# Paired lane-list loads, and a denser schedule of single-row fetches on the sync queue

A Trainium2 kernel in raw Bass, reviewed for correctness before it was run.

## The reference

~~~python
import numpy as np
import jax
import jax.numpy as jnp
def _softmax(x, axis=-1):
    return jax.nn.softmax(x, axis=axis)
def _gelu(x):
    return jax.nn.gelu(x, approximate=True)
def _silu(x):
    return jax.nn.silu(x)
def _sigmoid(x):
    return jax.nn.sigmoid(x)
def _layernorm(x, axis=-1, eps=1e-05):
    m = jnp.mean(x, axis=axis, keepdims=True)
    v = jnp.var(x, axis=axis, keepdims=True)
    return (x - m) / jnp.sqrt(v + eps)
def _scatter_add(tgt, idx, src, axis=0):
    return tgt.at[idx].add(src)
def _segment_sum(src, seg, n):
    return jax.ops.segment_sum(src, seg, n)
kernel_name = 'mk_gnn_resnorm_d1_gnn_r8_8cd8c2'
def setup_inputs(seed: int=0):
    np.random.seed(seed)
    _w = jnp.asarray
    def _rec_inputs():
        import jax
        import jax.numpy as jnp
        _gk = jax.random.key(seed)
        x = -0.000202 + 1 * jax.random.normal(jax.random.fold_in(_gk, 1), (6250, 128), jnp.float32)
        _s = jax.random.randint(jax.random.fold_in(_gk, 2), (100000,), 0, 6250, jnp.int32)
        _d = jax.random.randint(jax.random.fold_in(_gk, 3), (100000,), 0, 6250, jnp.int32)
        _loop = jnp.arange(6250, dtype=jnp.int32)
        src = jnp.concatenate([_s, _d, _loop])
        dst = jnp.concatenate([_d, _s, _loop])
        _o = jnp.argsort(dst, stable=True)
        src = src[_o]
        dst = dst[_o]
        edge_attr_128 = -6.47781e-05 + 0.999943 * jax.random.normal(jax.random.fold_in(_gk, 11), (206250, 128), jnp.float32)
        return (x, src, dst, edge_attr_128)
    x, src, dst, edge_attr_128 = _rec_inputs()
    def _L0_gnn_setup():
        import jax, jax.numpy as jnp
        import numpy as np
        N_NODES = 6250
        N_EDGES = 200000
        F = 128
        UNITS = 128
        def leaky_relu2(x):
            return jnp.where(x > 0, x, 0.2 * x)
        def glorot(key, shape):
            lim = np.sqrt(6.0 / (shape[0] + shape[1]))
            return jax.random.uniform(key, shape, jnp.float32, -lim, lim)
        key = jax.random.key(seed)
        ks = jax.random.split(key, 8)
        node = jax.random.normal(ks[0], (N_NODES, F), jnp.float32)
        edge = jax.random.normal(ks[1], (N_EDGES, F), jnp.float32)
        edge_index = jax.random.randint(ks[2], (N_EDGES, 2), 0, N_NODES, jnp.int64)
        W_lin = glorot(ks[3], (F, UNITS))
        b_lin = jnp.zeros((UNITS,), jnp.float32)
        W_att = glorot(ks[4], (2 * F, UNITS))
        b_att = jnp.zeros((UNITS,), jnp.float32)
        w_alpha = glorot(ks[5], (UNITS, 1))
        return {'node': node, 'edge': edge, 'edge_index': edge_index, 'W_lin': W_lin, 'b_lin': b_lin, 'W_att': W_att, 'b_att': b_att, 'w_alpha': w_alpha}
    _L0_gnn_all = _L0_gnn_setup()
    _L0_gnn_in = {k: v for k, v in _L0_gnn_all.items() if k in ('W_lin', 'b_lin', 'W_att', 'b_att', 'w_alpha')}
    del _L0_gnn_all
    return {'x': x, 'src': src, 'dst': dst, 'edge_attr_128': edge_attr_128, 'L0_gnn_W_lin': _L0_gnn_in['W_lin'], 'L0_gnn_b_lin': _L0_gnn_in['b_lin'], 'L0_gnn_W_att': _L0_gnn_in['W_att'], 'L0_gnn_b_att': _L0_gnn_in['b_att'], 'L0_gnn_w_alpha': _L0_gnn_in['w_alpha']}
def reference(x, src, dst, edge_attr_128, L0_gnn_W_lin, L0_gnn_b_lin, L0_gnn_W_att, L0_gnn_b_att, L0_gnn_w_alpha):
    import jax
    import jax.numpy as jnp
    def _L0_gnn_ref(node, edge, edge_index, W_lin, b_lin, W_att, b_att, w_alpha):
        import jax, jax.numpy as jnp
        import numpy as np
        N_NODES = 6250
        N_EDGES = 200000
        F = 128
        UNITS = 128
        def leaky_relu2(x):
            return jnp.where(x > 0, x, 0.2 * x)
        def glorot(key, shape):
            lim = np.sqrt(6.0 / (shape[0] + shape[1]))
            return jax.random.uniform(key, shape, jnp.float32, -lim, lim)
        recv = edge_index[:, 0]
        send = edge_index[:, 1]
        n_in = node[recv]
        n_out = node[send]
        wn_out = n_out @ W_lin + b_lin
        e_ij = leaky_relu2(jnp.concatenate([n_in, n_out], axis=-1) @ W_att + b_att)
        a_ij = (e_ij @ w_alpha)[:, 0]
        seg_max = jax.ops.segment_max(a_ij, recv, num_segments=N_NODES)
        seg_max = jnp.where(jnp.isfinite(seg_max), seg_max, 0.0)
        a_exp = jnp.exp(a_ij - seg_max[recv])
        denom = jax.ops.segment_sum(a_exp, recv, num_segments=N_NODES)
        alpha = a_exp / jnp.maximum(denom[recv], 1e-12)
        n_i = jax.ops.segment_sum(alpha[:, None] * wn_out, recv, num_segments=N_NODES)
        return jax.nn.elu(n_i)
    edge_index_t = jnp.stack([src, dst], axis=1)
    x = _layernorm(x + _L0_gnn_ref(x, edge_attr_128, edge_index_t, L0_gnn_W_lin, L0_gnn_b_lin, L0_gnn_W_att, L0_gnn_b_att, L0_gnn_w_alpha), axis=-1)
    return x
_drawn_inputs = setup_inputs
def setup_inputs(seed=0):
    import zlib
    import numpy as np
    out = dict(_drawn_inputs(seed))
    spreads = {'L0_gnn_b_lin': (0.0, 0.1), 'L0_gnn_b_att': (0.0, 0.8)}
    factors = {}
    for name, (base, spread) in spreads.items():
        noise = np.random.default_rng([zlib.crc32(name.encode()), seed]).standard_normal(out[name].shape)
        drawn = base * np.exp(spread * noise) if base else spread * noise
        out[name] = jnp.asarray(drawn.astype(out[name].dtype))
    for name, factor in factors.items():
        out[name] = (out[name] * factor).astype(out[name].dtype)
    return out
~~~

## The kernel before

This version passed the check below.

Parts that the change does not touch are left out, as marked.

~~~python
from contextlib import ExitStack
import concourse.bass as bass
from concourse import mybir
F32 = mybir.dt.float32
BF16 = mybir.dt.bfloat16
I32 = mybir.dt.int32
ALU = mybir.AluOpType
ACT = mybir.ActivationFunctionType
AX_X = mybir.AxisListType.X
P = 128
BIG = float(2.0 ** 100)
LOW = float(2.0 ** 90)
EPS = 1e-5
SLOPE = 0.2
def gnn_kernel(nc, x, src, dst, w_lin, b_lin, w_att, b_att, w_alpha, out):
    N, F = x.shape
    E = src.shape[0]
    NB = -(-N // P)
    TAIL = N - (NB - 1) * P
    C = 4
    CHUNK = C * P
    PER = 4
    UNIT = P
    U = 8
    R = 2 * F + 1
    ONES = 2 * F
    W = 512
    PIECE = W // 2
    LOCAL = W.bit_length() - 1
    PHASES = LOCAL + P.bit_length() - 1
    UNIT_BITS = UNIT.bit_length() - 1
    PAD_PLACES = NB * (UNIT - 1)
    PROWS = -(-PAD_PLACES // W)
    PC = PROWS * W // P
    PAD_ROW = NB * P
    SENDER_BITS = 13
    BLOCK_BITS = SENDER_BITS + UNIT_BITS
    MARK = 1 << 30
    OPEN = 3
    SETS = OPEN + 1
    WINDOWS = W * P // UNIT
    HALVES = 2
    LEFT = HALVES * (NB - 1)
    KEPT = WINDOWS - LEFT
    NO = KEPT // PER
    LEFT_ROWS = LEFT * UNIT // W
    FULL_ROWS = P - LEFT_ROWS
    FROM = [0] + [W * P + n * FULL_ROWS * W for n in range(OPEN)]
    E_L = E - FROM[OPEN]
    ROWS_L, REST_L = E_L // W, E_L % W
    LEFT_AT = [None] + [FULL_ROWS] * (OPEN - 1) + [ROWS_L + 1]
    PADS_FROM = LEFT_AT[OPEN] + LEFT_ROWS
    NL = -(-((E_L + LEFT * UNIT + PAD_PLACES) // UNIT) // PER)
    NCHS = [NO] * OPEN + [NL]
    BEGIN = [NO * s for s in range(SETS)]
    NCH = sum(NCHS)
    EACH_LEFT = LEFT * UNIT // P
    assert F == P and KEPT == NO * PER and LEFT * UNIT == LEFT_ROWS * W and NO <= P and NB <= 50
    assert 0 < REST_L and PADS_FROM % 2 == 1 and 64 < PADS_FROM < 96 and PADS_FROM + PROWS <= P
    assert PAD_ROW % P == 0 and PAD_ROW + P <= 1 << SENDER_BITS and W == CHUNK
    def phases_of(s):
        return PHASES if s == OPEN else PHASES - HALVES.bit_length() + 1
    def runs_of(s):
        return 2 * (phases_of(s) - LOCAL)
    def phase_of(run):
        return LOCAL + (run + 1) // 2
    def stages_of(s, run):
        stages = LOCAL if run % 2 == 0 else (run + 1) // 2
        if run == runs_of(s) - 1:
            stages += LOCAL - UNIT_BITS
        return stages
    starts_in, ends_in, now = [], [], 0
    for run in range(runs_of(OPEN)):
        starts_in.append(now)
        now = (now + (LOCAL * (LOCAL + 1) // 2 if run == 0 else stages_of(OPEN, run))) % 2
        ends_in.append(now)
        now = 1 - now
    PAD_AT = ends_in[0]
    SORTED = [(starts_in[runs_of(s) - 1] + stages_of(s, runs_of(s) - 1)) % 2 for s in range(SETS)]
    PREPARING = 3
    COUNTING = 11
    PADDING = 10
    GAP = 1
    LANE_RING = 4
    ROWS_EACH = 8
    ROW_CHUNKS = -(-UNIT // ROWS_EACH)
    RING_S = 2
    COUNTS_S = 4
    def run_ends_of(s):
        step = PREPARING + LOCAL * (LOCAL - 1) // 4 + (COUNTING + PADDING if s == OPEN else 0)
        ends = []
        for run in range(runs_of(s)):
            step += -(-stages_of(s, run) // 2)
            ends.append(step - 1)
            step += GAP
        return ends
    run_ends = [None] + [run_ends_of(s) for s in range(1, SETS)]
    SORT_FROM, SORTED_AT = [None, 1], [None]
    for s in range(1, SETS):
        SORTED_AT.append(SORT_FROM[s] + run_ends[s][-1])
        SORT_FROM.append(SORTED_AT[s] + 14)
    turn_at = {SORT_FROM[s] + run_ends[s][run] + 1: (s, run) for s in range(1, SETS) for run in range(runs_of(s) - 1)}
    rows_at = {SORTED_AT[s] + 1: s for s in range(1, SETS)}
    windows_at = {SORTED_AT[s] + 2: s for s in range(1, OPEN)}
    order_at = {SORTED_AT[s] + 3: s for s in range(1, OPEN)}
    places_at = {SORTED_AT[s] + 4 + n: (s, n) for s in range(1, OPEN) for n in (0, 1)}
    edges_at = {SORTED_AT[s] + 12: s + 1 for s in range(1, OPEN)}
    scatter_at = {SORTED_AT[s] + 14: s for s in range(1, OPEN)}
    read_at = {SORTED_AT[s] + 18: s for s in range(1, OPEN)}
    left_at = {SORT_FROM[s] + 6: s for s in range(1, SETS)}
# ... lines 111 to 115 left out
    EMPTY_AT = SORTED_AT[OPEN - 1] + 3
    PADS_AT = SORT_FROM[OPEN] + PREPARING + COUNTING + LOCAL * (LOCAL - 1) // 4 + PADDING - 1
    TOTALS_AT = SORT_FROM[OPEN] + PREPARING + COUNTING + 1
    RAW_AT, LAST_AT, COUNT_AT = 12, 20, 23
# ... lines 120 to 122 left out
    GROUPS = PER
    GROUP = KEPT // GROUPS
    boundary_at = {BEGIN[s + 1] - 3: s for s in range(OPEN)}
    group_at = {BEGIN[s] + NO // GROUPS * (g + 1) + 1: (s, g) for s in range(OPEN) for g in range(GROUPS - 1)}
    X_LESS_AT = 100
    single_no = {k: n for n, k in enumerate(range(ROW_CHUNKS - 1, NCH, ROW_CHUNKS))}
    single_of = {n: k for k, n in single_no.items()}
    units_by_pool = {k: [c for c in range(C) if c < C - 1 or k not in single_no] for k in range(NCH)}
    come = [0] * NCH
    for k in range(NCH):
        come[k] = (come[k - U] if k >= U else 0) + 16 * len(units_by_pool[k])
    assert all(at + U + 2 < BEGIN[s] for at, s in senders_at.items())
# ... lines 135 to 147 left out
    QUADS = -(-NB // 4)
    PAIRS = -(-NB // 2)
    TABLE_BEFORE = [0, 1, 2, 3, 4, 5, 6, 7, 8]
    TABLE_BEHIND = {1: [9, 10], 3: [11, 12], 5: [13, 14], 6: [15], 7: [16, 17], 8: [18, 19], 9: [20, 21], 10: [22, 23]}
    TABLE_LAST = [24]
    table = nc.dram_tensor("qv_table", [(NB + 1) * P, R], F32, kind="Internal").ap()
    flat_table = table.rearrange("n r -> (n r)")
    pads_dram = nc.dram_tensor("pads", [P, PC], F32, kind="Internal").ap()
    sorted_dram = [nc.dram_tensor(f"windows{s}", [WINDOWS, UNIT], F32, kind="Internal").ap() for s in range(OPEN)]
    lanes_dram = [nc.dram_tensor(f"lane_list{s}", [P * W], BF16, kind="Internal").ap() for s in range(SETS)]
    with ExitStack() as ctx:
        def sb(name, shape, dt):
            return ctx.enter_context(nc.sbuf_tensor(name, shape, dt))
        def psum(name, shape, dt):
            return ctx.enter_context(nc.psum_tensor(name, shape, dt))
        def sem(name):
            return ctx.enter_context(nc.semaphore(name))
# ... lines 165 to 299 left out
        based = sem("based")
        pad_steps = sem("pad_steps")
        passing = sem("passing")
        pads_ready = sem("pads_ready")
        pads_stored = sem("pads_stored")
        pads_in = sem("pads_in")
        compared = [sem(f"compared{s}") for s in range(SETS)]
        run_done = [sem(f"run_done{s}") for s in range(SETS)]
        turned = sem("turned")
        turn_out = sem("turn_out")
        aside_ps = sem("aside_ps")
        aside_out = sem("aside_out")
        windowed = sem("windowed")
        ranked = sem("ranked")
        placed = sem("placed")
        parts_made = sem("parts_made")
        chosen_ready = sem("chosen_ready")
        chosen_ps = sem("chosen_ps")
        scattered = sem("scattered")
        kept_in = [sem(f"kept_in{s}") for s in range(OPEN)]
        firsts_in = [sem(f"firsts_in{s}") for s in range(OPEN)]
        lanes_made = sem("lanes_made")
        lanes_ready = sem("lanes_ready")
        lanes_stored = [sem(f"lanes_stored{s}") for s in range(SETS)]
        lanes_in = [sem(f"lanes_in{r}") for r in range(LANE_RING)]
        unpacked = sem("unpacked")
        blocks_ready = sem("blocks_ready")
        cleared = sem("cleared")
        blk_packed = sem("blk_packed")
        fresh_ready = sem("fresh_ready")
        unit_block_ready = sem("unit_block_ready")
        entered = sem("entered")
        lasts_ready = sem("lasts_ready")
        carry_ready = sem("carry_ready")
        xT_ps = sem("xT_ps")
        xT_ready = sem("xT_ready")
        pqv_ps = sem("pqv_ps")
        p_ready = sem("p_ready")
        p_staged = sem("p_staged")
        qv_ready = sem("qv_ready")
        qv_stored = [sem("qv_stored0"), sem("qv_stored1")]
        pad_rows_ready = sem("pad_rows_ready")
        pad_rows_stored = sem("pad_rows_stored")
        w_cols_ready = sem("w_cols_ready")
        single_found = sem("single_found")
        single_ready = sem("single_ready")
        fetched = [sem(f"fetched{n}") for n in range(COUNTS_S)]
        gathered = [sem(f"gathered{r}") for r in range(U)]
        onehotT_ready = sem("onehotT_ready")
        hidden_done = sem("hidden_done")
        sloped_ready = sem("sloped_ready")
# ... lines 351 to 373 left out
        SLICES = 7
        BY = NB // SLICES
        LEAD = 2
        FILLS = 9
        X_STEP = 4
        assert SLICES * BY == NB
        BATCHES = [(0, 3), (3, 5), (5, 6), (6, 7)]
        LAST_V = 4
        assert BATCHES[-1][1] * BY == NB
        def blocks_of(engine, k, times=1):
            word = nc.values_load_multi_w_load_instructions(
                packed[:, k:k + 1],
# ... lines 386 to 392 left out
        def rows_at_unit(k, c):
            if c == C - 1 and k in single_no:
                return single_rows[:, single_no[k] % RING_S, :]
            return rows[:, k % U, c, :]
        def fetched_in(n):
            return fetched[n % COUNTS_S], (n // COUNTS_S + 1) * UNIT * 16
        def place(k):
            s = min(k // NO, OPEN)
            return s, k - BEGIN[s]
        block = ctx.enter_context(nc.Block())
        @block.sync
        def _(sp):
# ... lines 405 to 417 left out
            for g in range(PAIRS):
                n = min(2, NB - 2 * g)
                sp.wait_ge(qv_ready, g + 1)
                sp.dma_start(table[2 * g * P:(2 * g + n) * P, :].rearrange("(n p) r -> p n r", p=P),
                             qv_out[:, g % 2, 0:n, :]).then_inc(qv_stored[g % 2], 16)
            sp.wait_ge(pad_rows_ready, 3)
            sp.dma_start(table[PAD_ROW:PAD_ROW + P, :], pad_rows[:]).then_inc(pad_rows_stored, 16)
            def read_kept(s):
                sp.wait_ge(scattered, 64 * (s + 1))
                sp.dma_start(kept[0:NO, :], sorted_dram[s][0:KEPT, :].rearrange("(n c) e -> n (c e)", c=PER)).then_inc(kept_in[s], 16)
                sp.dma_start(firsts[0:GROUP, 0, :].bitcast(F32),
                             sorted_dram[s][0:KEPT, 0:1].rearrange("(g m) e -> m (g e)", m=GROUP), allow_slow_non_contiguous=True).then_inc(firsts_in[s], 16)
                following = sorted_dram[s][1:KEPT + 1, 0:1].rearrange("(g m) e -> m (g e)", m=GROUP)
                sp.dma_start(firsts[0:GROUP - 1, 1, :].bitcast(F32), following[0:GROUP - 1, :],
                             allow_slow_non_contiguous=True).then_inc(firsts_in[s], 16)
                sp.dma_start(firsts[GROUP - 1:GROUP, 1, 0:GROUPS - 1].bitcast(F32),
                             following[GROUP - 1:GROUP, 0:GROUPS - 1], allow_slow_non_contiguous=True).then_inc(firsts_in[s], 16)
            def store_lanes(s):
                sp.wait_ge(lanes_ready, s + 1)
                n = NCHS[s]
                sp.dma_start(lanes_dram[s][0:n * W].rearrange("(n w) -> n w", w=W), lane_rows[0:n, :]).then_inc(lanes_stored[s], 16)
            sp.wait_ge(cleared, 5)
            sp.wait_ge(aside_ps, aside_no["rows", 0])
            load_edges(1)
            read_kept(0)
            store_lanes(0)
            def lanes_of(k):
                s, n = place(k)
                if k >= LANE_RING:
                    sp.wait_ge(onehotT_ready, k - LANE_RING + 1)
                if n == 0:
                    sp.wait_ge(lanes_stored[s], 16)
                sp.dma_start(lanes_all[:, k % LANE_RING, :],
                             lanes_dram[s][n * CHUNK:(n + 1) * CHUNK].rearrange("(a e) -> a e", a=1).to_broadcast([P, CHUNK])
                             ).then_inc(lanes_in[k % LANE_RING], 16)
            def besides(k):
                if k == RAW_AT:
                    sp.wait_ge(raw_ready, 1)
                    sp.dma_start(rows_i[0:ROWS_L, :], src[FROM[OPEN]:E - REST_L].rearrange("(p c) -> p c", c=W)).then_inc(raw_in, 16)
                    sp.dma_start(rows_i[ROWS_L:ROWS_L + 1, 0:REST_L],
                                 src[E - REST_L:E].rearrange("(p c) -> p c", p=1)).then_inc(raw_in, 16)
                if k in edges_at:
                    s = edges_at[k]
                    sp.wait_ge(aside_ps, aside_no["rows", s - 1])
                    if s == OPEN:
                        sp.wait_ge(emptied, 2)
                    load_edges(s)
                if k in read_at:
                    read_kept(read_at[k])
                if k in left_at:
                    s = left_at[k]
                    sp.wait_ge(prepared[s], 2)
                    sp.dma_start(keys[LEFT_AT[s]:LEFT_AT[s] + LEFT_ROWS, 0, :],
                                 sorted_dram[s - 1][KEPT:WINDOWS, :].rearrange("(n c) e -> n (c e)", c=PER)).then_inc(left_in, 16)
                    if s == OPEN:
                        sp.dma_start(left[:].bitcast(F32), sorted_dram[s - 1][KEPT:WINDOWS, :].rearrange("w e -> (w e)").rearrange(
                            "(p n) -> p n", n=EACH_LEFT)).then_inc(counts_in, 16)
                if k in store_at:
                    store_lanes(store_at[k])
                if k == PADS_AT + 6:
                    sp.wait_ge(pads_ready, 1)
                    sp.dma_start(pads_dram[:], pad_out[:]).then_inc(pads_stored, 16)
                if k == PADS_AT + 7:
                    sp.wait_ge(pads_stored, 16)
                    sp.dma_start(keys[PADS_FROM:PADS_FROM + PROWS, PAD_AT, :],
                                 pads_dram[:].rearrange("p c -> (p c)").rearrange("(q w) -> q w", w=W)).then_inc(pads_in, 16)
            def fetch_rows(k):
                n = k // ROW_CHUNKS
                if n not in single_of:
                    return
                s, row = place(single_of[n])
                first = k % ROW_CHUNKS * ROWS_EACH
                if first == 0:
                    sp.wait_ge(single_ready, s + 1)
                    if n >= RING_S:
                        sp.wait_ge(high_sums_done, single_of[n - RING_S] + 1)
                for r in range(first, min(first + ROWS_EACH, UNIT), 8):
                    starts = nc.values_load_multi_w_load_instructions(
                        single_at[row:row + 1, s % 2, r:r + 8], engines=(mybir.EngineType.SP,), min_val=0,
                        max_val=(PAD_ROW + P - 1) * R,
                        skip_runtime_bounds_check_because="they are rows of the table, times the length of a row")[1]
                    for i in range(8):
                        sp.dma_start(single_rows[r + i:r + i + 1, n % RING_S, :],
                                     flat_table[bass.ds(starts[i], R)].rearrange("(a r) -> a r", a=1)
                                     ).then_inc(fetched_in(n)[0], 16)
            sp.wait_ge(qv_stored[0], 16 * (PAIRS - PAIRS // 2))
            sp.wait_ge(qv_stored[1], 16 * (PAIRS // 2))
            sp.wait_ge(pad_rows_stored, 16)
            for k in range(NCH):
                lanes_of(k)
                besides(k)
                fetch_rows(k)
            for first, end in BATCHES:
                last = min(end * BY, NB - LAST_V)
                sp.wait_ge(normed_a, last)
                sp.dma_start(out[first * BY * P:last * P, :].rearrange("(b p) f -> p b f", p=P),
                             x_sb[:, first * BY:last, :]).then_inc(stored, 16)
            sp.wait_ge(normed_v, LAST_V)
            sp.dma_start(out[(NB - LAST_V) * P:(NB - 1) * P, :].rearrange("(b p) f -> p b f", p=P),
                         x_sb[:, NB - LAST_V:NB - 1, :]).then_inc(stored, 16)
            sp.dma_start(out[(NB - 1) * P:N, :], x_sb[0:TAIL, NB - 1, :]).then_inc(stored, 16)
            sp.wait_ge(qv_stored[0], 16 * (PAIRS - PAIRS // 2))
            sp.wait_ge(qv_stored[1], 16 * (PAIRS // 2))
            sp.wait_ge(stored, 16 * (len(BATCHES) + 2))
        @block.gpsimd
        def _(pool):
            g = nc.gpsimd
            g.iota(block_i[:], pattern=[[1, NB + 1]], base=0, channel_multiplier=0).then_inc(consts, 1)
            g.iota(part_i[:], pattern=[[0, 1]], base=0, channel_multiplier=1).then_inc(consts, 1)
            g.iota(pad_i[:], pattern=[[1, PC]], base=0, channel_multiplier=PC).then_inc(consts, 1)
            g.iota(window_i[:], pattern=[[1, PER]], base=0, channel_multiplier=PER).then_inc(consts, 1)
            g.iota(places_i[:], pattern=[[1, KEPT]], base=0, channel_multiplier=0).then_inc(parts_made, 1)
            pool.wait_ge(filled, 4)
            for t, one in ((identf, 1.0), (other, 0.0)):
                g.affine_select(out=t[:], in_=t[:], compare_op=ALU.not_equal, fill=one, base=0,
                                pattern=[[-1, P]], channel_multiplier=1).then_inc(consts, 1)
# ... lines 534 to 552 left out
            def scatter(s):
                pool.wait_ge(aside_out, aside_no["rows", s])
                pool.wait_ge(placed, s + 1)
                pool.nop(nofuse=True)
                for c in range(PER):
                    g.indirect_dma_start(
                        out=sorted_dram[s], out_offset=bass.IndirectOffsetOnAxis(ap=place_i[:, c:c + 1], axis=0),
                        in_=rows_of[:, c * UNIT:(c + 1) * UNIT], in_offset=None,
                    ).then_inc(scattered, 16)
# ... lines 562 to 582 left out
        def _(act):
            a = nc.scalar
            act.wait_ge(filled, 1)
            for part in (0, 32, 64):
                a.dma_start(bias_f[part:part + 1, 0:F], b_att.rearrange("(a d) -> a d", a=1)).then_inc(weights_in, 16)
                a.dma_start(bias_f[part:part + 1, 2 * F:3 * F], b_lin.rearrange("(a d) -> a d", a=1)).then_inc(weights_in, 16)
            a.dma_start(w_row[:], w_alpha.rearrange("d a -> a d").to_broadcast([P, F])).then_inc(weights_in, 16)
            a.dma_start(w_col[:], w_alpha).then_inc(weights_in, 16)
            a.dma_start(w3[:, 0:F], w_att[0:F, :]).then_inc(weights_in, 16)
# ... lines 592 to 623 left out
            for run in range(runs_of(0) - 1):
                for h in (0, 1):
                    act.wait_ge(turned, 2 * run + h + 1)
                    at = slice(h * PIECE, (h + 1) * PIECE)
                    piece_out(0, run, turned_ps[:, h * CHUNK:h * CHUNK + PIECE], keys[:, 1 - ends_in[run], at]).then_inc(turn_out, 1)
                for g in TABLE_BEHIND.get(run, []):
                    table_pair(g)
# ... lines 631 to 633 left out
            def rows_out(s):
                if s:
                    act.wait_ge(scattered, 64 * min(s, OPEN))
                    aside_copy(("rows", s), rows_of[:], aside)
                else:
# ... lines 639 to 692 left out
            def step(k):
# ... lines 694 to 703 left out
                besides(k)
            def besides(k):
                if k in turn_at:
                    s, run = turn_at[k]
# ... lines 708 to 751 left out
        def _(pe):
# ... lines 753 to 819 left out
            def choose_senders():
                pe.wait_ge(aside_out, aside_no["rows", 0])
                pe.wait_ge(parts_made, 5)
                for c in range(PER):
# ... lines 824 to 834 left out
            def hidden(k):
                pe.wait_ge(onehotT_ready, k + 1)
                pe.wait_ge(p_staged, k + 1)
                if k >= 2:
                    pe.wait_ge(leaky_ready, k - 1)
                pe.wait_ge(gathered[k % U], come[k])
                if k in single_no:
                    pe.wait_ge(*fetched_in(single_no[k]))
                whole = hidden_ps[:, k % 2, :]
                for c in range(C):
# ... lines 845 to 857 left out
            def turn_weights(k):
# ... lines 859 to 863 left out
                mm.then_inc(weights_done, 1)
            def unit_sums(k, first, end, done):
                pe.wait_ge(weights_ready, k + 1)
                if k >= 1:
                    pe.wait_ge(sums_ready, (k - 1) * PER + end)
                for c in range(first, end):
                    mm = t.matmul(unit_sums_ps[:, c, :], weights[:, k % 2, c * P:(c + 1) * P],
# ... lines 871 to 886 left out
            def step(k):
# ... lines 888 to 896 left out
                besides(k)
            def besides(k):
                if k in turn_at:
                    s, run = turn_at[k]
# ... lines 901 to 946 left out
        def _(dve):
# ... lines 948 to 985 left out
            def pack_keys(s, packing):
                first, second = keys_i[packing, 0, :], keys_i[packing, 1, :]
                v.tensor_scalar(first, first, SENDER_BITS, MARK, ALU.logical_shift_left, ALU.bitwise_or).then_inc(prepared[s], 1)
                dve.wait_ge(prepared[s], 1)
                v.tensor_tensor(first, first, second, ALU.bitwise_or).then_inc(prepared[s], 1)
            def sign_rows(s):
                dve.wait_ge(prepared[s], 2)
# ... lines 993 to 1010 left out
            def find_windows(s):
                n = 7 * s
                dve.wait_ge(aside_ps if s == 0 else aside_out, aside_no["rows", s])
                windows = (aside if s == 0 else rows_of[:]).rearrange("p (c e) -> p c e", c=PER)
                v.tensor_reduce(limits[:, 0, :], windows, AX_X, ALU.max).then_inc(windowed, 1)
                v.tensor_reduce(limits[:, 1, :], windows, AX_X, ALU.min).then_inc(windowed, 1)
                dve.wait_ge(windowed, n + 2)
                v.tensor_scalar(limit_blocks[:], limits[:].bitcast(I32), BLOCK_BITS, 63, ALU.arith_shift_right,
# ... lines 1019 to 1028 left out
                v.tensor_tensor(ranks[:].rearrange("p (c n) -> p c n", c=PER), identf[:].unsqueeze(1).to_broadcast([P, PER, P]),
                                rank[:].unsqueeze(2).to_broadcast([P, PER, P]), ALU.mult).then_inc(windowed, 1)
            def find_places(s, half):
                dve.wait_ge(aside_ps, aside_no["order", s])
# ... lines 1033 to 1044 left out
            def split_senders():
                dve.wait_ge(aside_out, aside_no["rows", 0])
                dve.wait_ge(parts_made, 1)
                for h, mask in ((0, 63), (1, (1 << SENDER_BITS) - 64)):
# ... lines 1049 to 1063 left out
            def find_lanes(s):
                if s:
                    dve.wait_ge(lanes_stored[s - 1], 16)
                if s < OPEN:
# ... lines 1068 to 1072 left out
                    if s >= 2:
                        dve.wait_ge(*fetched_in(max(n for k, n in single_no.items() if place(k)[0] == s - 2)))
                    v.tensor_scalar(single_at[0:NO, s % 2, :], kept_i[0:NO, (PER - 1) * UNIT:PER * UNIT], (1 << SENDER_BITS) - 1,
                                    None, ALU.bitwise_and).then_inc(single_found, 1)
# ... lines 1077 to 1079 left out
                else:
                    dve.wait_ge(aside_out, aside_no["rows", s])
                    v.tensor_scalar(kept_i[:], rows_i[:], (1 << SENDER_BITS) - 1, None, ALU.bitwise_and).then_inc(lanes_made, 1)
                    v.tensor_scalar(bits[:], rows_i[:], SENDER_BITS, P - 1, ALU.arith_shift_right,
                                    ALU.bitwise_and).then_inc(lanes_made, 1)
                    dve.wait_ge(lanes_made, s + 1)
                    v.tensor_scalar(lane_rows[:], kept_i[:], float(PAD_ROW), float(P), ALU.is_ge, ALU.mult).then_inc(lanes_made, 1)
                    dve.wait_ge(lanes_made, s + 3)
                    v.tensor_tensor(lane_rows[:], lane_rows[:], bits[:], ALU.add).then_inc(lanes_ready, 1)
                    dve.wait_ge(*fetched_in(max(n for k, n in single_no.items() if place(k)[0] == s - 2)))
                    v.tensor_scalar(single_at[:, s % 2, :], kept_i[:, (PER - 1) * UNIT:PER * UNIT], float(R), None,
                                    ALU.mult).then_inc(single_ready, 1)
# ... lines 1092 to 1103 left out
            def find_blocks(s):
# ... lines 1105 to 1108 left out
                if s == OPEN:
                    v.tensor_scalar(blocks[:, 0:units], blocks[:, 0:units], float(NB - 1), None, ALU.min).then_inc(blocks_ready, 1)
                    dve.wait_ge(blocks_ready, s + 1)
                four = blocks[0:1, 0:units].rearrange("a (w n) -> a n w", n=4)
# ... lines 1113 to 1120 left out
                later = fresh_at[:, first + 1:first + units, 0]
                v.memset(fresh_at[:, first:first + 1, 0], 0.5 * BIG).then_inc(fresh_ready, 1)
                v.tensor_tensor(later, blocks[:, 1:units], blocks[:, 0:units - 1], ALU.not_equal).then_inc(fresh_ready, 1)
                dve.wait_ge(fresh_ready, 3 * s + 2)
# ... lines 1125 to 1147 left out
            def empty_last():
                dve.wait_ge(aside_ps, aside_no["rows", OPEN - 1])
                v.memset(keys_i[:, 0, :], PAD_ROW + P - 1).then_inc(emptied, 1)
                v.memset(keys_i[:, 1, :], PAD_ROW).then_inc(emptied, 1)
            def empty_raw():
                dve.wait_ge(scattered, 64)
                v.memset(rows_i, PAD_ROW).then_inc(raw_ready, 1)
            def find_raw_blocks():
                dve.wait_ge(raw_in, 32)
# ... lines 1157 to 1179 left out
            def padding():
# ... lines 1181 to 1183 left out
                v.tensor_scalar(edges_of[:], twice[:], 0.5, None, ALU.mult).then_inc(based, 1)
                v.tensor_scalar(nb_i[:], twice[:], 0.5, float(UNIT - 1), ALU.mult, ALU.add).then_inc(based, 1)
                dve.wait_ge(based, 3)
                v.tensor_scalar(nb_i[:], nb_i[:], UNIT_BITS, None, ALU.arith_shift_right).then_inc(based, 1)
# ... lines 1188 to 1281 left out
            def within(now, done, mirrored=False):
# ... lines 1283 to 1287 left out
                for n in range(small + LEAD):
                    for h, stage in ((0, n), (1, n - LEAD)):
                        if 0 <= stage < small:
# ... lines 1291 to 1294 left out
                            compare(keys[:, side, at], keys[:, 1 - side, at], PIECE >> (stage + 1)).then_inc(
                                run_done[0] if end else compared[0], 1)
                            if not end:
                                done += 1
                                left_to[h] = done
                return done
            done = within(now, done, mirrored=True)
            for run in range(1, runs_of(0)):
# ... lines 1303 to 1305 left out
                if run % 2:
                    stages = phase - LOCAL
                    for h in (0, 1):
                        side = [keys[:, n, h * PIECE:(h + 1) * PIECE] for n in (now, 1 - now)]
                        dve.wait_ge(turn_out, 2 * (run - 1) + h + 1)
                        for n in range(stages):
                            if n:
                                dve.wait_ge(compared[0], done)
                            end = n == stages - 1
                            compare(side[n % 2], side[1 - n % 2], 1 << (stages - 1 - n)).then_inc(
                                run_done[0] if end else compared[0], 1)
                            if not end:
                                done += 1
                    if run == runs_of(0) - 1:
                        dve.wait_ge(run_done[0], 2 * runs_of(0))
                        now = (now + stages) % 2
                        for stage in range(LOCAL - 1, UNIT_BITS - 1, -1):
                            if stage < LOCAL - 1:
                                dve.wait_ge(compared[0], done)
                            end = stage == UNIT_BITS
                            compare(keys[:, now, :], keys[:, 1 - now, :], 1 << stage).then_inc(
                                run_done[0] if end else compared[0], 1)
                            now, done = 1 - now, done if end else done + 1
                else:
                    dve.wait_ge(turn_out, 2 * run)
                    done = within(now, done)
            assert now == SORTED[0]
            find_windows(0)
            split_senders()
            find_places(0, 0)
            find_places(0, 1)
            choose_kept()
            find_first_senders()
            find_lanes(0)
            dve.wait_ge(aside_ps, aside_no["cols", 0])
            find_blocks(0)
            dve.wait_ge(blk_packed, 4)
            dve.wait_ge(fresh_ready, 3)
            dve.wait_ge(cleared, 3)
            def make_onehot(k):
                dve.wait_ge(lanes_in[k % LANE_RING], (k // LANE_RING + 1) * 16)
                if k >= 4:
                    dve.wait_ge(masked_done, k - 3)
                v.tensor_scalar(onehotT[:, k % 4, :], lanes_all[:, k % LANE_RING, :], part_f[:], None, ALU.is_equal).then_inc(onehotT_ready, 1)
            def leaky_relu(k):
                dve.wait_ge(sloped_ready, k + 1)
                if k >= 2:
                    dve.wait_ge(masked_done, k - 1)
                v.tensor_tensor(leaky[:, k % 2, :], hidden_ps[:, k % 2, :], sloped[:, k % 2, :],
                                ALU.max).then_inc(leaky_ready, 1)
            def lowest(k):
                dve.wait_ge(masked_done, k + 1)
                n = place(k)[1]
                v.tensor_reduce(lows_at[:, n * PER:(n + 1) * PER, 1], masked_ps[:, k % 2, :].rearrange("p (i e) -> p i e", i=PER), AX_X,
                                ALU.max, negate=True).then_inc(unit_low_ready, 1)
            def new_peaks(k):
                s, n = place(k)
                if n == 0:
                    dve.wait_ge(fresh_ready, 3 * (s + 1))
                    if s:
                        dve.wait_ge(aside_out, aside_no["old", s - 1])
                dve.wait_ge(unit_low_ready, k + 1)
                if k >= 1:
                    dve.wait_ge(new_low_ready, k)
                at = n * 2 * PER
                first = peaks[:, at:at + 1]
                v.tensor_tensor_scan(peaks[:, at + 1:at + 1 + 2 * PER], fresh[:, k * (2 * PER):(k + 1) * (2 * PER)],
                                     lows[:, at:at + 2 * PER], first, ALU.max, ALU.min).then_inc(new_low_ready, 1)
            def grow(k):
                dve.wait_ge(new_low_ready, k + 1)
# ... lines 1376 to 1379 left out
                v.tensor_tensor(growth[:, k % 4, :], pairs[:, :, 0], pairs[:, :, 1], ALU.subtract).then_inc(growth_ready, 1)
            def add_sums(k, i, of):
                if i == 0:
                    dve.wait_ge(shrink_ready, k + 1)
# ... lines 1384 to 1386 left out
                if k >= 1 or i:
                    dve.wait_ge(sums_ready, k * PER + i)
                at = sums[:, bass.ds(of[i], 1), :].rearrange("p a f -> p (a f)")
                v.scalar_tensor_tensor(out=at, in0=at, scalar=shrink[:, k % 4, i:i + 1], in1=unit_sums_ps[:, i, :],
                                       op0=ALU.mult, op1=ALU.add).then_inc(sums_ready, 1)
# ... lines 1392 to 1400 left out
            sorting_now, steps = None, 0
            def besides(k):
                nonlocal sorting_now, steps
                for s in range(1, SETS):
# ... lines 1405 to 1449 left out
            for k in range(NCH):
                step(k)
            dve.wait_ge(sums_ready, NCH * PER)
            v.tensor_scalar(recip[:], sums[:, :, F], 1e-12, None, ALU.max).then_inc(finish, 1)
            dve.wait_ge(finish, 1)
            v.reciprocal(recip[:], recip[:]).then_inc(finish, 1)
            dve.wait_ge(finish, 2)
            for g in range(SLICES):
                at = slice(g * BY, (g + 1) * BY)
                n = sums[:, at, 0:F]
                v.tensor_tensor(n, n, recip[:, at].unsqueeze(2).to_broadcast([P, BY, F]), ALU.mult).then_inc(divided, 1)
            dve.wait_ge(x_less, -(-NB // X_STEP))
            for n, (first, end) in enumerate(BATCHES):
                for g in range(first, end):
# ... lines 1464 to 1466 left out
                    v.scalar_tensor_tensor(out=y, in0=elu_work[:, at, :], scalar=1.0, in1=y,
                                           op0=ALU.min, op1=ALU.add).then_inc(mixed, 1)
                    dve.wait_ge(mixed, 2 * g + 1)
                    v.scalar_tensor_tensor(out=y, in0=sums[:, at, 0:F], scalar=0.0, in1=y,
# ... lines 1471 to 1479 left out
                at = slice(first * BY, end * BY)
                dve.wait_ge(measured, 2 * end)
                v.tensor_scalar(recip[:, at], moments[:, at, 1], EPS, None, ALU.add).then_inc(spread, 1)
                dve.wait_ge(sqrt_done, n + 1)
# ... lines 1484 to 1490 left out
_INS = ["x", "src", "dst", "L0_gnn_W_lin", "L0_gnn_b_lin", "L0_gnn_W_att", "L0_gnn_b_att", "L0_gnn_w_alpha"]
def kernel(**inputs):
# ... lines 1493 to 1498 left out
    for name in _INS:
        a = _np.ascontiguousarray(inputs[name])
        arrays[f"in_{name}"] = a
        args.append(nc.dram_tensor(f"in_{name}", a.shape, _mybir.dt.from_np(a.dtype), kind="ExternalInput").ap())
    shape = inputs["x"].shape
    args.append(nc.dram_tensor("out_0", shape, F32, kind="ExternalOutput").ap())
# ... lines 1505 to 1508 left out
~~~

## The change

The sync engine now loads the lane lists of two chunks in one broadcast DMA, so it pays the DMA issue and completion cost half as often. The time saved goes to fetching table rows. A chunk whose last unit comes from the sync queue now recurs every 12 chunks instead of every 16, which takes gathers off the Pool engine. The 128 rows of such a unit are spread over six pair-steps of 21 or 22 rows, with one register load per step.

~~~diff
--- before.py
+++ after.py
@@ -81,10 +81,11 @@
     COUNTING = 11
     PADDING = 10
     GAP = 1
     LANE_RING = 4
-    ROWS_EACH = 8
-    ROW_CHUNKS = -(-UNIT // ROWS_EACH)
+    ROW_PAIRS = 6
+    ROW_CHUNKS = 2 * ROW_PAIRS
+    ROWS_TO = [UNIT * n // ROW_PAIRS for n in range(ROW_PAIRS + 1)]
     RING_S = 2
     COUNTS_S = 4
     def run_ends_of(s):
         step = PREPARING + LOCAL * (LOCAL - 1) // 4 + (COUNTING + PADDING if s == OPEN else 0)
@@ -320,9 +321,9 @@
         firsts_in = [sem(f"firsts_in{s}") for s in range(OPEN)]
         lanes_made = sem("lanes_made")
         lanes_ready = sem("lanes_ready")
         lanes_stored = [sem(f"lanes_stored{s}") for s in range(SETS)]
-        lanes_in = [sem(f"lanes_in{r}") for r in range(LANE_RING)]
+        lanes_in = [sem(f"lanes_in{r}") for r in range(LANE_RING // 2)]
         unpacked = sem("unpacked")
         blocks_ready = sem("blocks_ready")
         cleared = sem("cleared")
         blk_packed = sem("blk_packed")
@@ -442,15 +443,16 @@
             read_kept(0)
             store_lanes(0)
             def lanes_of(k):
                 s, n = place(k)
+                m = min(2, NCH - k)
                 if k >= LANE_RING:
-                    sp.wait_ge(onehotT_ready, k - LANE_RING + 1)
+                    sp.wait_ge(onehotT_ready, k - LANE_RING + m)
                 if n == 0:
                     sp.wait_ge(lanes_stored[s], 16)
-                sp.dma_start(lanes_all[:, k % LANE_RING, :],
-                             lanes_dram[s][n * CHUNK:(n + 1) * CHUNK].rearrange("(a e) -> a e", a=1).to_broadcast([P, CHUNK])
-                             ).then_inc(lanes_in[k % LANE_RING], 16)
+                sp.dma_start(lanes_all[:, k % LANE_RING:k % LANE_RING + m, :].rearrange("p m e -> p (m e)"),
+                             lanes_dram[s][n * CHUNK:(n + m) * CHUNK].rearrange("(a e) -> a e", a=1).to_broadcast([P, m * CHUNK])
+                             ).then_inc(lanes_in[k // 2 % (LANE_RING // 2)], 16)
             def besides(k):
                 if k == RAW_AT:
                     sp.wait_ge(raw_ready, 1)
                     sp.dma_start(rows_i[0:ROWS_L, :], src[FROM[OPEN]:E - REST_L].rearrange("(p c) -> p c", c=W)).then_inc(raw_in, 16)
@@ -485,28 +487,28 @@
                 n = k // ROW_CHUNKS
                 if n not in single_of:
                     return
                 s, row = place(single_of[n])
-                first = k % ROW_CHUNKS * ROWS_EACH
+                first, end = ROWS_TO[k % ROW_CHUNKS // 2], ROWS_TO[k % ROW_CHUNKS // 2 + 1]
                 if first == 0:
                     sp.wait_ge(single_ready, s + 1)
                     if n >= RING_S:
                         sp.wait_ge(high_sums_done, single_of[n - RING_S] + 1)
-                for r in range(first, min(first + ROWS_EACH, UNIT), 8):
-                    starts = nc.values_load_multi_w_load_instructions(
-                        single_at[row:row + 1, s % 2, r:r + 8], engines=(mybir.EngineType.SP,), min_val=0,
-                        max_val=(PAD_ROW + P - 1) * R,
-                        skip_runtime_bounds_check_because="they are rows of the table, times the length of a row")[1]
-                    for i in range(8):
-                        sp.dma_start(single_rows[r + i:r + i + 1, n % RING_S, :],
-                                     flat_table[bass.ds(starts[i], R)].rearrange("(a r) -> a r", a=1)
-                                     ).then_inc(fetched_in(n)[0], 16)
+                starts = nc.values_load_multi_w_load_instructions(
+                    single_at[row:row + 1, s % 2, first:end], engines=(mybir.EngineType.SP,), min_val=0,
+                    max_val=(PAD_ROW + P - 1) * R,
+                    skip_runtime_bounds_check_because="they are rows of the table, times the length of a row")[1]
+                for r in range(first, end):
+                    sp.dma_start(single_rows[r:r + 1, n % RING_S, :],
+                                 flat_table[bass.ds(starts[r - first], R)].rearrange("(a r) -> a r", a=1)
+                                 ).then_inc(fetched_in(n)[0], 16)
             sp.wait_ge(qv_stored[0], 16 * (PAIRS - PAIRS // 2))
             sp.wait_ge(qv_stored[1], 16 * (PAIRS // 2))
             sp.wait_ge(pad_rows_stored, 16)
-            for k in range(NCH):
+            for k in range(0, NCH, 2):
                 lanes_of(k)
                 besides(k)
+                besides(k + 1)
                 fetch_rows(k)
             for first, end in BATCHES:
                 last = min(end * BY, NB - LAST_V)
                 sp.wait_ge(normed_a, last)
@@ -1342,9 +1344,9 @@
             dve.wait_ge(blk_packed, 4)
             dve.wait_ge(fresh_ready, 3)
             dve.wait_ge(cleared, 3)
             def make_onehot(k):
-                dve.wait_ge(lanes_in[k % LANE_RING], (k // LANE_RING + 1) * 16)
+                dve.wait_ge(lanes_in[k // 2 % (LANE_RING // 2)], (k // LANE_RING + 1) * 16)
                 if k >= 4:
                     dve.wait_ge(masked_done, k - 3)
                 v.tensor_scalar(onehotT[:, k % 4, :], lanes_all[:, k % LANE_RING, :], part_f[:], None, ALU.is_equal).then_inc(onehotT_ready, 1)
             def leaky_relu(k):
~~~

## The check

The check is the build for the chip, then a run in the instruction-level simulator with its race detector on. The run must end, and the outputs must be finite and agree with the reference within bounds. The ways it can end:

A. it passes
B. a data race: two accesses to the same memory (SBUF, PSUM or DRAM) that nothing orders, a PSUM bank conflict among them
C. a semaphore race: a wait that different increments can meet, or an increment or clear that is not ordered with a wait and can change what the wait sees
D. deadlock or hang: instructions wait on each other for ever, whether the build finds the cycle, the simulator stops, or the run times out
E. NaN or inf turns up in an output or on the way
F. wrong values: finite, but they differ from the reference by more than the check allows
G. a read of memory that was never written or still holds another tile's data, or an access out of bounds
H. the build refuses the kernel: no space, an operand or instruction that the hardware rules do not allow, or a check of the builder such as low-precision accumulation
I. the chip stops the program with an error

## The review, before the run

Constants: NB = 49, NO = 104, NL = 103, NCHS = [104, 104, 104, 103], NCH = 415, BEGIN = [0, 104, 208, 312].

**Pairs across sets.** Every BEGIN is even, so a pair from `range(0, NCH, 2)` never straddles two lane lists, and `n == 0` always falls on an even `k`. NCH is odd; at `k = 414`, `m = min(2, NCH - k)` is 1, so neither the DRAM slice nor the ring slice runs over. `besides(415)` matches none of the keys that can be computed.

**`lanes_all` reuse.** The pair `k, k+1` overwrites the slots of `k-4, k-3`. `wait_ge(onehotT_ready, k - LANE_RING + m)` asks for `k-2` increments, so `make_onehot(k-3)` has completed. At 414 it asks for 411, and only slot 2 is written.

**`lanes_in`.** Pair `q = k//2` uses semaphore `q % 2` and target `(q//2 + 1)*16`, which equals `(k // LANE_RING + 1) * 16`. Pair q+2 is normally issued after both waits on pair q.
- The exception is 414, which may increment while `make_onehot(411)` has yet to wait.
- That target was already met before `make_onehot(410)` ran, so the late increments cannot stand in for missing ones.

**Row split.** `ROWS_TO` = [0, 21, 42, 64, 85, 106, 128]. With ROW_CHUNKS = 12, `k % ROW_CHUNKS // 2` visits 0..5. That gives 128 DMAs and 2048 increments per fetch, matching `UNIT * 16`. Singles are 11, 23, ..., 407 (n = 0..33); n = 34 returns early. The largest count is 9*2048 = 18432, up from 14336.

**`single_rows` ring.** Fetch n waits for `high_sums_done` of chunk 12n-13, while lanes through 12n+1 are already issued. PE can therefore get there.

**`single_at` slots.** The last singles of sets 0 and 1 are n = 7 (k = 95) and n = 16 (k = 203). `find_lanes(2)` and `find_lanes(3)` wait on those through `fetched_in`. The first fetch for set 2 now starts at k = 204 and waits for `single_ready` 3. SORTED_AT[2] is 163 and `read_at` is 181, so this leaves room.

**Semaphore `fetched`.** n = 7 and n = 15 share `fetched[3]`, and n = 15 is fetched at k = 180..190, probably while DVE waits for n = 7 in `find_lanes(2)`. n = 16 and n = 24 may overlap similarly.
- In the old schedule the later fetch on that semaphore appears ordered with the wait, so this overlap is new.
- Fetch n = 11 starts only after PE has waited for n = 7, through `high_sums_done`. The threshold 4096 can therefore only be reached by n = 3 and n = 7.
- By then the wait is already satisfied. Only a checker that rejects any concurrent increment would object.

**Hangs on SP.**
- `besides` for odd k runs behind the same `onehotT_ready` level as before. For even k it runs one level later, with one more lane list issued.
- `besides(k+1)` now precedes the last row fetch for single k+1. The tight case is k = 95, where `left_at` waits for `prepared[2]`. The old code had the same order, because 95 was a single there too.
- The pads steps 224 and 225 fall in one pair. The single served then is 227, and neither wait needs it.
- `edges_at` 87 and 175, and `read_at` 93 and 181, wait for work several steps older.

**Pool counts.** `units_by_pool` and `come` derive from `single_no`, so the wait on `gathered` follows the new schedule.

**Build.** `values_load_multi_w_load_instructions` now takes 21 or 22 values instead of 8, all live at once before the first row's DMA, plus address temporaries. A limit on registers or on values per load would refuse it. No visible line shows such a limit, though the old hard-coded step of 8 is suggestive.

**Shapes and numerics.** The rearranged destination is contiguous [P, m*512] and matches the broadcast source. No arithmetic changes; which queue fetches a unit does not affect its values.

Least trusted: the 22-value register load, then the overlap on `fetched`.

A 65%, B 2%, C 12%, D 5%, E 1%, F 2%, G 1%, H 11%, I 1%.

Forecast: A

## The result

The version passed the check. It also gave the right result on a Trainium2 chip.

## Which parts matter

Each of these was run through the same check:

- the change without its part at lines 324 to 324 (from `lanes_in = [sem(f"lanes_in{r}") for r in range(LANE_RING)]`) of the kernel before: passed the check
- the change without its part at lines 446 to 452 (from `if k >= LANE_RING:`) of the kernel before: was refused by the build ("IndexError: list index out of range /   line 1506, in kernel: gnn_kernel(nc, *args) /   line 404, in gnn_kernel: @block.sync")

## Why

The change passed the check. With 415 chunks and set starts at 0, 104, 208 and 312, the risky places work out as follows.

**Pairs and sets.** Every set starts at an even chunk, so a pair from `range(0, NCH, 2)` stays inside one lane list and meets `n == 0`. The last trip, k = 414, has one chunk, and `m = min(2, NCH - k)` makes it 1. An odd `NO` would make a pair straddle two lists: the slice would run past the stored chunks, and the wait on `lanes_stored` would be missed. Not run.

**Reuse of `lanes_all`.** Pair k, k+1 overwrites the slots of k-4 and k-3. `sp.wait_ge(onehotT_ready, k - LANE_RING + m)` asks for k-2 one-hots, so chunk k-3 has been read. With the old `+ 1`, chunk k-3 could still be unread while its slot is written. Not run.

**`lanes_in`.** Two semaphores serve alternate pairs. The load of pair q+2 on the same semaphore is issued after both waits on pair q, through the same `onehotT_ready` wait. The exception is 414, which may increment before `make_onehot(411)` waits. That target was already met for chunk 410, so nothing is read early.

The results of the two runs with a part left out turn on this name only. With four semaphores the check still passes, because indices 2 and 3 go unused. With the old `lanes_of`, `lanes_in[k % LANE_RING]` indexes a list of two with k = 2, and the build stops with the IndexError. That run never reached the simulator, so it says nothing about the ring wait.

**Fetch counts.** `ROWS_TO` is 0, 21, 42, 64, 85, 106, 128, so six steps issue 128 DMAs and 2048 increments, the `UNIT * 16` in `fetched_in`. Six steps of 21 rows would give 2016, and PE would wait for ever. Not run.

**`single_rows` and `fetched`.** Fetch n waits for `high_sums_done` of the single two before it, which frees its ring slot. The Trainium skill's "DMA: Bandwidth & Descriptors" says an intermediate semaphore value does not tell which bytes have landed. Here fetch n+4, on the same semaphore, starts only after PE has used fetch n, so the total for n comes from n and earlier fetches alone.

**`single_at`.** `find_lanes(2)` waits for fetch 7 and `find_lanes(3)` for fetch 16. Fetches 15 (k = 180 to 190) and 24 (k = 288 to 298) use the same semaphores and need `single_ready` 2 and 3. Those gates alone do not order their increments with those waits, but both targets are already met when these fetches start.

**Waits of SP on DVE.** The first fetch of set 1 stays at k = 96, of set 2 moves from 208 to 204, and of set 3 from 304 to 312. Set 1 has the least room, with its read at step 93. The old version passed with that start, and the new one has one more lane list issued there.

**Build.** A load of 21 or 22 values was accepted.

The evidence does not settle how close the register load is to a limit. It also does not show whether the increments for 414, 15 or 24 really overlapped their waits in the run, or whether the checker accepts such an overlap in general. Where DVE calls `find_lanes` lies in lines left out.

## On a chip

On the chip up to 16 engines finish a DMA independently, as "DMA: Bandwidth & Descriptors" states, so row and lane loads may land in another order than in the simulator. The code meets that with waits on full totals, together with the ordering that holds back a later load on the same semaphore until the earlier total has been met, and this version did give the right result on a Trainium2 chip.

## The review in hindsight

The forecast was right. The deciding step was to work out who can raise each reused semaphore: "The threshold 4096 can therefore only be reached by n = 3 and n = 7." That separated an increment that is merely concurrent from one that could meet a wait early. The same reasoning closed the `lanes_in` exception at 414.

The place named least trusted, the 22-value register load, was accepted by the build. The step of 8 in the old code was suggestive only.

One gap is real but small. The review checked the first fetch only for set 2, "at k = 204", which had moved earlier. Set 1 has the least room: its first fetch is at k = 96, three steps after `read_at` 93. It needed the remark that the old schedule also began there, with one lane list fewer issued.

## What to carry to other kernels

When single loads become paired loads over a ring, recompute the reuse wait for the last slot written, the odd last trip, and whether a pair can cross a boundary in the source. When a fetch recurs at a new period, redo the increments per fetch, the first fetch of each set against the wait that feeds it, and which fetches share a semaphore. Where an increment may overlap a wait, find out which work can reach the target, and whether the work being waited for has met it before that increment can come.
